# A change to a kernel

A Trainium2 kernel in raw Bass. Each change is traced through the code before it is run; then its result is given, and at the end why.

## The inputs

From the reference program:

~~~python
kernel_name = 'mk_flamingo_gated_d2_seqx_r8_c1a875'
~~~

The reference program's inputs, by name, type and shape:

~~~text
x: float32 [32, 128, 128]
ctx_1024: float32 [32, 128, 128]
g_xattn: float32 [2]
g_ffn: float32 [2]
L0_xattn_Wq: float32 [128, 128]
L0_xattn_bq: float32 [128]
L0_xattn_Wk: float32 [128, 128]
L0_xattn_bk: float32 [128]
L0_xattn_Wv: float32 [128, 128]
L0_xattn_bv: float32 [128]
L0_xattn_Wo: float32 [128, 128]
L0_xattn_bo: float32 [128]
L0_ffn_Wqkv: float32 [6, 128, 3072]
L0_ffn_q_scale: float32 [6, 64]
L0_ffn_k_scale: float32 [6, 64]
L0_ffn_Wo: float32 [6, 1024, 128]
L0_ffn_ln_g: float32 [6, 128]
L0_ffn_ln_b: float32 [6, 128]
L0_ffn_W1: float32 [6, 128, 682]
L0_ffn_b1: float32 [6, 682]
L0_ffn_W2: float32 [6, 341, 128]
L0_ffn_b2: float32 [6, 128]
L1_xattn_Wq: float32 [128, 128]
L1_xattn_bq: float32 [128]
L1_xattn_Wk: float32 [128, 128]
L1_xattn_bk: float32 [128]
L1_xattn_Wv: float32 [128, 128]
L1_xattn_bv: float32 [128]
L1_xattn_Wo: float32 [128, 128]
L1_xattn_bo: float32 [128]
L1_ffn_weight_q: int8 [128, 128]
L1_ffn_weight_scale: float32 [128]
L1_ffn_bias: float32 [128]
~~~

## The kernel

This version passes the check below. Parts that the changes do not touch are left out, as marked.

~~~python
from contextlib import ExitStack
import numpy as np
import concourse.bass as bass
from concourse import mybir
F32 = mybir.dt.float32
BF16 = mybir.dt.bfloat16
I32 = mybir.dt.int32
I8 = mybir.dt.int8
ALU = mybir.AluOpType
ACT = mybir.ActivationFunctionType
X = mybir.AxisListType.X
XY = mybir.AxisListType.XY
P = 128
NB, S, D = 32, 128, 128
GB = 4
GT = GB * S
NG = NB // GB
# ... lines 18 to 21 left out
DEPTH, HD, WIN = 6, 64, 32
HALF = HD // 2
INNER = H * HD
IT = INNER // P
# ... lines 26 to 28 left out
BANKS = 8
BANK = 512
PAIR = 2 * BANK
UNITS = DEPTH * NB
# ... lines 33 to 41 left out
NEAR = 2 * WIN
# ... lines 43 to 78 left out
class Banks:
    def __init__(self, n):
        self.free = [()] * n
    def fill(self, pe, i, *taken):
        for sem, count in self.free[i]:
            pe.wait_ge(sem, count)
        self.free[i] = taken
def build(nc, dram):
    stack = ExitStack()
    with stack:
        def sb(name, shape, dt=F32, where=stack):
            return where.enter_context(nc.sbuf_tensor(name, shape, dt))
        def sem(name):
            return stack.enter_context(nc.semaphore(name))
        psum = stack.enter_context(nc.psum_tensor("psum", [P, BANKS, BANK], F32))
# ... lines 94 to 113 left out
        def phase_gate(engine, phase):
# ... lines 115 to 120 stand in the diff
        x1_w = [sb(f"x1_w{n}", [P, D]) for n in "qkvo"]
        x1_vecs = sb("x1_vecs", [P, 4])
        x1_b = [x1_vecs[:, i:i + 1] for i in range(4)]
        wq8 = sb("f_wq8", [P, D // 4], I32)
        w_scale, f_bias = sb("f_w_scale", [P, D]), sb("f_bias", [P, D])
        w_qkv = sb("w_qkv", [P, NB * S])
        w_o = sb("w_o", [P, IT, D])
# ... lines 128 to 132 left out
        def first_attention():
            with ExitStack() as here:
                def tile(name, shape, dt=F32):
                    return sb(f"x0_{name}", shape, dt, here)
                w_q, w_k, w_v, w_o = (tile(n, [P, D]) for n in ("wq", "wk", "wv", "wo"))
                b_q, b_k = tile("bq", [P, 1]), tile("bk", [P, 1])
                b_k_part = tile("bk_part", [P, 4])
                b_v = tile("bv", [P, D])
                b_o, gated_b_o = tile("bo", [P, 1]), tile("gated_bo", [P, 1])
# ... lines 142 to 156 left out
            loaded, biases_made, pad_ready = sem("x0_loaded"), sem("x0_biases_made"), sem("x0_pad_ready")
            LOADED, BIASES = 16 * 8, 3
# ... lines 159 to 161 left out
            scored, maxed, exped = ([sem(f"x0_{k}{half}") for half in range(2)] for k in ("scored", "maxed", "exped"))
# ... lines 163 to 165 left out
            FIRST, LAST = -6, NB + 10
# ... lines 167 to 191 left out
            def pe(pe):
                banks = Banks(BANKS)
                pe.wait_ge(mean_ready, 1)
                pe.wait_ge(x_loaded, 16)
                def mean(g, x):
# ... lines 197 to 201 left out
                def variance(g, x):
                    i = bank_of["variance" + x, g]
                    banks.fill(pe, i, (ln_logged, nth_root[x, g]))
                    pe.wait_ge(ln_squared, nth_square[x, g])
                    pe.matmul(bank("variance" + x, g), mean_mat[:, :], spread[x][g % 2][:, :], start=True, stop=True).then_inc(ln_variance_made, 1)
# ... lines 207 to 210 left out
                def project_k(g):
# ... lines 212 to 218 left out
                def project_v(g):
# ... lines 220 to 228 left out
                def project_q(g):
                    banks.fill(pe, bank_of["q", g], (biased_act, ACT_BIASES * g + 3))
                    pe.wait_ge(ln_scaled, nth_scale["0", g])
                    pe.matmul(bank("q", g), w_q[:, :], group(y, g), start=True, stop=True).then_inc(q_projected, 1)
# ... lines 233 to 254 left out
                def mix(b):
# ... lines 256 to 264 left out
                def project_out(g):
                    banks.fill(pe, bank_of["out", g], (gated, g + 1))
                    pe.wait_ge(mix_copied, GB * g + GB)
                    pe.matmul(bank("out", g), w_o[:, :], mixedT[g % 2][:, :], start=True, stop=True).then_inc(out_made, 1)
# ... lines 269 to 283 left out
            def act(act):
# ... lines 285 to 287 left out
                def square(g, x):
                    act.wait_ge(ln_centred_made, nth_centre[x, g])
                    if g >= 2:
                        act.wait_ge(ln_scaled, nth_scale[x, g - 2])
                    act.activation(spread[x][g % 2][:, :], centred[x][g % 2][:, :], ACT.Square).then_inc(ln_squared, 1)
                def root(g, x):
                    act.wait_ge(ln_variance_made, nth_variance[x, g])
                    act.activation(spread[x][g % 2][:, :], bank("variance" + x, g), ACT.Ln, bias=eps[:, 0:1]).then_inc(ln_logged, 1)
                    act.wait_ge(ln_logged, nth_root[x, g])
                    act.activation(spread[x][g % 2][:, :], spread[x][g % 2][:, :], ACT.Exp, scale=-0.5).then_inc(ln_rooted, 1)
# ... lines 298 to 301 left out
                def bias_k(g, j):
# ... lines 303 to 306 left out
                    act.activation(keys[g % 2][:, j, :], bank("k", g), ACT.Identity, bias=b_k_part[:, j:j + 1],
                                   scale=head_parts[:, j:j + 1]).then_inc(biased_act, 1)
                @each(NB)
                @opening
                def bias_q(g):
                    act.wait_ge(q_projected, g + 1)
                    if g >= 2:
                        act.wait_ge(scored[1], GB * (g - 1))
                    act.activation(queries[g % 2][:, :], bank("q", g), ACT.Identity, bias=b_q[:, 0:1], scale=inv_root).then_inc(biased_act, 1)
# ... lines 316 to 331 left out
                def copy_mix(b):
# ... lines 333 to 339 left out
                def gate_out(g):
# ... lines 341 to 343 left out
                    act.activation(update[g % 2][:, :], bank("out", g), ACT.Identity, bias=gated_b_o[:, :],
                                   scale=gates[:, 0:1]).then_inc(gated, 1)
# ... lines 346 to 358 left out
            def dve(dve):
# ... lines 360 to 366 left out
                def centre(g, x):
                    dve.wait_ge(ln_mean_made, nth_mean[x, g])
                    if g >= 2:
                        dve.wait_ge(ln_scaled, nth_scale[x, g - 2])
                    dve.tensor_tensor(centred[x][g % 2][:, :], group(xres, g), bank("mean" + x, g), ALU.subtract).then_inc(ln_centred_made, 1)
# ... lines 372 to 374 left out
                def bias_k(g, j):
# ... lines 376 to 389 left out
                def row_maxima(b, half):
# ... lines 391 to 427 left out
            def pool(pool):
# ... lines 429 to 431 left out
                def scale(g, x):
                    pool.wait_ge(ln_rooted, nth_root[x, g])
                    if x == "f":
                        pool.wait_ge(q_projected, g + 1)
                    pool.tensor_tensor(group(y, g), centred[x][g % 2][:, :], spread[x][g % 2][:, :], ALU.mult).then_inc(ln_scaled, 1)
# ... lines 437 to 450 left out
                def add_out(g):
                    pool.wait_ge(gated, g + 1)
                    pool.tensor_tensor(group(xres, g), group(xres, g), update[g % 2][:, :], ALU.add).then_inc(added, 1)
                for step in range(FIRST, LAST):
                    scale_0(step - SCALE["0"])
                    add_out(step - 7)
                    scale_f(step - SCALE["f"])
                    weigh_values(step - 1)
# ... lines 459 to 464 stand in the diff
                def tile(name, shape, dt=F32):
                    return sb(name, shape, dt, here)
                rot = tile("rot", [P, 4, 2, HALF])
                def ring(name, n, shape, dt=F32):
                    return [tile(f"f0_{name}{i}", shape, dt) for i in range(n)]
                xs = ring("xs", 2, [P, GB, S])
                squares = ring("squares", 2, [P, PAIR])
                times_cos = ring("times_cos", 2, [P, PAIR])
                times_sin = ring("times_sin", 2, [P, PAIR])
# ... lines 474 to 482 stand in the diff
                turned_blocks = [nc.dram_tensor(f"turned_blocks{i}", (P, INNER), F32, kind="Internal").ap() for i in range(2)]
                blocks = w_qkv[:, 3 * INNER:].rearrange("p (k j i) -> p k j i", k=4, j=IT)
                probsT = ring("probsT", 2, [P, S // WIN, IT, WIN])
                (outT,) = ring("outT", 1, [P, IT, GT])
                (mlp_xs,) = ring("mlp_xs", 1, [P, GB, S])
                (centred,) = ring("centred", 1, [P, GT])
# ... lines 489 to 496 left out
            projected = [sem(f"projected_{k}") for k in "qkv"]
            v_copied, v_placed = sem("v_copied"), sem("v_placed")
            V_PLACED, P_PLACED = 16 * 4, 16 * 4
            squared, producted, summed, rotations, normalised, turned, copied = (
                [sem(f"{n}_{k}") for k in "qk"]
                for n in ("squared", "producted", "summed", "rotations", "normalised", "turned", "copied"))
            clamped, norm_logged, rnormed = sem("clamped"), sem("norm_logged"), sem("rnormed")
            scored, masked, maxed, lowered, exped = sem("scored"), sem("masked"), sem("maxed"), sem("lowered"), sem("exped")
# ... lines 505 to 509 left out
            variance_made, spread_logged, rooted, scaled, xn_ready = (
# ... lines 511 to 517 stand in the diff
            pair_of, turn = {}, 0
            for step in range(UNITS + LAST):
                for stage, lag, every in ROTATING:
                    u = step - lag
# ... lines 522 to 527 stand in the diff
            def load_qk(sp, layer, part):
                if layer:
                    sp.wait_ge(projected[part], NB * layer)
# ... lines 531 to 536 left out
            def load_v(sp, layer):
                if layer:
                    sp.wait_ge(projected[2], NB * layer)
                sp.dma_start(w_qkv[:, 2 * INNER:3 * INNER], dram["l_wqkv"][layer, :, 2 * INNER:]).then_inc(wv_loaded, 16)
            def load_out(sp, layer):
                if layer:
                    sp.wait_ge(out_made, 2 * NG * layer)
                sp.dma_start(w_o[:, :, :], dram["l_wo"][layer].rearrange("(t p) d -> p t d", p=P)).then_inc(wo_loaded, 16)
            def load_mlp(sp, layer):
                if layer:
                    sp.wait_ge(y_ready, NG * layer)
# ... lines 548 to 556 left out
            def place_v(u, sp):
# ... lines 558 to 583 left out
            def load_first(sp):
# ... lines 585 to 589 left out
            def sp(sp):
                for step in range(UNITS + LAST):
# ... lines 592 to 598 left out
                    if layer < DEPTH - 1 and into == NB - 2:
                        load_qk(sp, layer + 1, 0)
                    if 0 < layer < DEPTH and into == 5:
                        load_out(sp, layer)
                    if 0 < layer < DEPTH and into == 12:
# ... lines 604 to 612 stand in the diff
                    i = pair_of["qkv"[part], u]
                    banks.fill(pe, i, (producted[part] if part < 2 else v_copied, u + 1))
# ... lines 615 to 623 left out
                    mm.then_inc(projected[part], 1)
# ... lines 625 to 634 left out
                def scores(u):
# ... lines 636 to 639 left out
                    for t in range(IT):
                        for window in range(S // WIN):
                            these = slice(window * WIN, (window + 1) * WIN)
                            near = slice(max(window - 1, 0) * WIN, max(window + 1, 2) * WIN)
                            for j in range(2):
                                rows = slice(HD * j, HD * j + HD)
                                at = j * BANK + t * NEAR
# ... lines 647 to 652 left out
                def mix(u):
# ... lines 654 to 658 left out
                    for t in range(IT // 2):
                        for windows, source in ((slice(0, 2), 0), (slice(2, 3), 1), (slice(3, 4), 2)):
                            for c in range(2):
                                for half in range(2):
# ... lines 663 to 671 left out
                                    at = half * BANK + t * S
# ... lines 673 to 678 left out
                def project_out(n):
# ... lines 680 to 689 left out
                def mlp_mean(g):
                    i = pair_of["mean", g]
                    banks.fill(pe, i, (centred_made, g + 1))
                    pe.wait_ge(mlp_xs_ready, g + 1)
                    pe.matmul(pairs[i][:, 0:GT], mean_mat[:, :], mlp_x2, start=True, stop=True).then_inc(mean_made, 1)
                @each(UNITS)
                @closing
                def mlp_variance(g):
                    i = pair_of["variance", g]
                    banks.fill(pe, i, (spread_logged, g + 1))
                    pe.wait_ge(mlp_squared, g + 1)
                    pe.matmul(pairs[i][:, 0:GT], mean_mat[:, :], spread[:, :], start=True, stop=True).then_inc(variance_made, 1)
                @each(UNITS)
                @closing
                def mlp_up(g, t):
# ... lines 705 to 714 left out
                def mlp_down(g):
# ... lines 716 to 722 left out
                for step in range(UNITS + LAST):
# ... lines 724 to 729 left out
                    project_out(step - 6)
                    mlp_up(step - 11, 0)
                    mlp_mean(step - 7)
                    mlp_up(step - 11, 1)
                    mlp_variance(step - 10)
# ... lines 735 to 742 stand in the diff
                def exp_tables():
                    if not tables_at["exp"]:
                        act.preload_act_table_set("natural_log_exp_and_others")
# ... lines 746 to 752 left out
                def prepare(g):
                    if g >= NG:
                        act.wait_ge(y_ready, g - NG + 1)
                    if g >= 2:
                        for part in range(3):
                            act.wait_ge(projected[part], GB * (g - 1))
                    shifted(xs[g % 2], g).then_inc(xs_ready, 1)
                @each(UNITS)
                def copy_v(u):
                    act.wait_ge(projected[2], u + 1)
# ... lines 763 to 766 left out
                def square(u, part):
                    act.wait_ge(projected[part], u + 1)
                    if u >= 1:
                        act.wait_ge(summed[part], u)
                    act.activation(squares[part][:, :], pair("qk"[part], u), ACT.Square).then_inc(squared[part], 1)
# ... lines 772 to 794 left out
                def copy_mix(u):
# ... lines 796 to 802 left out
                def mlp_shift(g):
# ... lines 804 to 810 left out
                def mlp_square(g):
                    act.wait_ge(centred_made, g + 1)
                    if g >= 1:
                        act.wait_ge(scaled, g)
                    act.activation(spread[:, :], centred[:, :], ACT.Square).then_inc(mlp_squared, 1)
                @each(UNITS)
                @closing
                def mlp_log(g):
                    exp_tables()
                    act.wait_ge(variance_made, g + 1)
                    act.activation(spread[:, :], pair("variance", g)[:, 0:GT], ACT.Ln, bias=eps[:, 0:1]).then_inc(spread_logged, 1)
                @each(UNITS)
                @closing
                def mlp_root(g):
                    exp_tables()
                    act.wait_ge(spread_logged, g + 1)
                    act.activation(spread[:, :], spread[:, :], ACT.Exp, scale=-0.5).then_inc(rooted, 1)
                @each(UNITS)
                @closing
                def mlp_affine(g):
# ... lines 831 to 833 left out
                    if g % NG == 0:
                        act.wait_ge(mlp_loaded, MLP * (g // NG + 1))
                    act.activation(xn[:, :], centred[:, :], ACT.Identity, bias=v_ln[:, 1:2], scale=v_ln[:, 0:1]).then_inc(xn_ready, 1)
                @each(UNITS)
                @closing
                def mlp_gelu(g, t):
# ... lines 840 to 846 left out
                for step in range(-1, UNITS + LAST):
# ... lines 848 to 857 left out
                    mlp_log(step - 10)
                    mlp_root(step - 10)
                    mlp_gelu(step - 11, 0)
                    mlp_gelu(step - 11, 1)
# ... lines 862 to 869 stand in the diff
                        dve.wait_ge(q_and_k_loaded[i], QK * (layer + 1))
# ... lines 871 to 888 left out
                def sum_squares(u, part):
# ... lines 890 to 892 left out
                    dve.tensor_reduce(sumsq[u % 2][:, part * H:(part + 1) * H],
                                      squares[part][:, :].rearrange("p (s h d) -> p h s d", s=2, h=H), axis=XY,
                                      op=ALU.add).then_inc(summed[part], 1)
# ... lines 896 to 908 left out
                def row_maxima(u):
                    dve.wait_ge(masked, u + 1)
                    if u >= 2:
                        dve.wait_ge(lowered, u - 1)
                    dve.tensor_reduce(negmax[u % 2][:, :], probs[u % 3][:, :, :], axis=X, op=ALU.max, negate=True).then_inc(maxed, 1)
# ... lines 914 to 930 left out
                def add_out(n):
# ... lines 932 to 940 left out
                def mlp_centre(g):
                    dve.wait_ge(mean_made, g + 1)
                    if g >= 1:
                        dve.wait_ge(xn_ready, g)
                    dve.tensor_tensor(centred[:, :], mlp_x2, pair("mean", g)[:, 0:GT], ALU.subtract).then_inc(centred_made, 1)
                @each(UNITS)
                @closing
                def mlp_hidden(g, t):
                    o, n = FTILES[t]
                    dve.wait_ge(gelu_made, 3 * g + t + 1)
                    dve.scalar_tensor_tensor(gelu[0:n, t, :], pair(f"up{t}", g)[0:n, 0:GT], b_1[0:n, t:t + 1],
                                             gelu[0:n, t, :], ALU.add, ALU.mult).then_inc(hidden_made, 1)
                @each(UNITS)
                @closing
                def add_down(g):
                    dve.wait_ge(down_made, g + 1)
                    dve.wait_ge(y_mid, 2 * g + 2)
                    dve.scalar_tensor_tensor(group(y, g % NG), pair("down", g)[:, 0:GT], v_ln[:, 2:3], group(y, g % NG),
                                             ALU.add, ALU.add).then_inc(y_ready, 1)
                for step in range(UNITS + LAST):
# ... lines 961 to 969 left out
                    add_out(step - 6)
                    mlp_hidden(step - 11, 0)
                    add_down(step - 13)
                    sum_squares(step, 1)
                    mlp_hidden(step - 11, 1)
# ... lines 975 to 982 stand in the diff
                @each(UNITS)
                def lower(u):
                    pool.wait_ge(maxed, u + 1)
                    pool.tensor_tensor(probs[u % 3][:, :, :], probs[u % 3][:, :, :],
                                       negmax[u % 2][:, :].unsqueeze(2).broadcast_to([P, H, NEAR]), ALU.add).then_inc(lowered, 1)
# ... lines 988 to 993 left out
                def rotate(u, part):
# ... lines 995 to 997 left out
                    pool.tensor_tensor(rotated[u % 2][:, part].rearrange("p h (s d) -> p s h d", s=2),
                                       halves(times_cos[part][:, :]), halves(times_sin[part][:, :]), ALU.add).then_inc(rotations[part], 1)
# ... lines 1000 to 1008 left out
                def mlp_scale(g):
                    pool.wait_ge(rooted, g + 1)
                    pool.tensor_tensor(centred[:, :], centred[:, :], spread[:, :], ALU.mult).then_inc(scaled, 1)
                for step in range(UNITS + LAST):
# ... lines 1013 to 1015 left out
                    lower(step - 3)
# ... lines 1017 to 1025 stand in the diff
                    return sb(f"x1_{name}", shape, dt, here)
                b_k_part = tile("bk_part", [P, 4])
                gated_b_o = tile("gated_bo", [P, 1])
                ctx = w_qkv[:, :].rearrange("p (g n) -> p g n", g=NG)
                centred = [tile(f"centred{i}", [P, GT]) for i in range(2)]
                spread = [tile(f"spread{i}", [P, GT]) for i in range(2)]
                queries = [tile(f"queries{i}", [P, GT]) for i in range(2)]
# ... lines 1033 to 1038 stand in the diff
                probsT = [tile(f"probsT{i}", [P, H, S]) for i in range(2)]
# ... lines 1040 to 1046 stand in the diff
                stats = [tile(f"f_stats{i}", [P, GB, 6]) for i in range(2)]
                meanvar = [tile(f"f_meanvar{i}", [P, GB, 2]) for i in range(2)]
                rstd, amax, inv = ([tile(f"f_{n}{i}", [P, GB]) for i in range(2)] for n in ("rstd", "amax", "inv"))
                steps = [tile(f"f_steps{i}", [P, GB, D], BF16) for i in range(2)]
# ... lines 1051 to 1053 left out
            w_q, w_k, w_v, w_o = x1_w
            b_q, b_k, b_v, b_o = x1_b
            inv_root = float(XD) ** -0.5
            loaded, ctx_here, biases_made, pad_ready = sem("x1_loaded"), sem("x1_ctx_here"), sem("x1_biases_made"), sem("x1_pad_ready")
            out_bias_made, residual_added = sem("x1_out_bias_made"), sem("x1_residual_added")
            LOADED, BIASES = 16 * 11, 4
# ... lines 1060 to 1062 left out
            scored, maxed, exped, normalised = ([sem(f"x1_{k}{half}") for half in range(2)] for k in ("scored", "maxed", "exped", "normalised"))
# ... lines 1064 to 1078 left out
            steps_turned, steps_copied, multiplied = sem("f1_steps_turned"), sem("f1_steps_copied"), sem("f1_multiplied")
            scales_made, x_biased, rescaled, finished = (
# ... lines 1081 to 1087 stand in the diff
            bank_of, turn = {}, 0
            for step in range(FIRST, LAST):
# ... lines 1090 to 1102 left out
            def load_ctx(sp):
                sp.dma_start(w_qkv[:, :], dram["ctxT"]).then_inc(ctx_here, 16)
            def sp(sp):
                for g in range(NG):
                    sp.wait_ge(finished, g + 1)
                    sp.dma_start(dram["out"][g * GB:(g + 1) * GB].rearrange("b s d -> s b d"),
                                 result[g % 2][:, :, :]).then_inc(stored[g % 2], 16)
# ... lines 1110 to 1120 stand in the diff
                    banks.fill(pe, bank_of["mean", g], (ln_centred_made, before + g + 1))
                    pe.wait_ge(residual_added, g + 1)
                    pe.matmul(bank("mean", g), mean_mat[:, :], group(xres, g), start=True, stop=True).then_inc(ln_mean_made, 1)
                @each(NB)
                @opening
                def variance(g):
                    banks.fill(pe, bank_of["variance", g], (ln_logged, before + g + 1))
                    pe.wait_ge(ln_squared, before + g + 1)
                    pe.matmul(bank("variance", g), mean_mat[:, :], spread[g % 2][:, :], start=True, stop=True).then_inc(ln_variance_made, 1)
                @each(NB)
# ... lines 1131 to 1136 stand in the diff
                def project_v(g):
                    banks.fill(pe, bank_of["v", g], (v_placed, g + 1))
                    for i in range(GB):
                        mm = pe.matmul(bank("v", g)[:, i * D:(i + 1) * D], ctx[:, g, i * S:(i + 1) * S], w_v[:, :], start=True, stop=True)
                    mm.then_inc(v_projected, 1)
                @each(NB)
                @opening
                def project_q(g):
                    banks.fill(pe, bank_of["q", g], (biased_act, ACT_BIASES * g + 3))
                    pe.wait_ge(ln_scaled, before + g + 1)
                    pe.matmul(bank("q", g), w_q[:, :], group(y, g), start=True, stop=True).then_inc(q_projected, 1)
                @each(NB)
                def scores(b, half):
                    g, cols = b // GB, slice((b % GB) * S, (b % GB + 1) * S)
                    banks.fill(pe, 4 + 2 * half, (exped[half], b + 1))
# ... lines 1152 to 1159 stand in the diff
                                       keys[g % 2][rows, :, cols], start=True, stop=True, tile_position=(rows.start, 0))
                    mm.then_inc(scored[half], 1)
# ... lines 1162 to 1170 left out
                def mix(b):
                    i, v, at = bank_of["mix", b], vpad[b // GB % 2], (b % GB) * P
# ... lines 1173 to 1188 left out
                def project_out(g):
                    banks.fill(pe, bank_of["out", g], (gated, g + 1))
                    pe.wait_ge(mix_made, GB * g + GB)
                    pe.matmul(bank("out", g), w_o[:, :], mixedT[g % 2][:, :], start=True, stop=True).then_inc(out_made, 1)
# ... lines 1193 to 1211 left out
                def multiply(g):
                    banks.fill(pe, bank_of["mu", g], (rescaled, g + 1))
                    if g == 0:
                        pe.wait_ge(weights_made, WQ)
                    pe.wait_ge(steps_copied, g + 1)
# ... lines 1217 to 1223 stand in the diff
                    mean(step + 6)
# ... lines 1225 to 1230 left out
                    project_q(step + 1)
                    mix(step - 2)
                    transpose_weights(step - 1, 1)
                    project_k(step + 3)
# ... lines 1235 to 1243 stand in the diff
                    act.wait_ge(ln_centred_made, before + g + 1)
                    if g >= 2:
                        act.wait_ge(ln_scaled, before + g - 1)
                    act.activation(spread[g % 2][:, :], centred[g % 2][:, :], ACT.Square).then_inc(ln_squared, 1)
                @each(NB)
                @opening
                def root(g):
                    act.wait_ge(ln_variance_made, before + g + 1)
                    act.activation(spread[g % 2][:, :], bank("variance", g), ACT.Ln, bias=eps[:, 0:1]).then_inc(ln_logged, 1)
                    act.wait_ge(ln_logged, before + g + 1)
                    act.activation(spread[g % 2][:, :], spread[g % 2][:, :], ACT.Exp, scale=-0.5).then_inc(ln_rooted, 1)
                @each(NB)
                @opening
                def bias_k(g, j):
                    act.wait_ge(k_projected, g + 1)
                    act.wait_ge(biased_dve, DVE_BIASES * g + 2)
                    if g >= 2:
                        act.wait_ge(scored[1], GB * (g - 1))
                    act.activation(keys[g % 2][:, j, :], bank("k", g), ACT.Identity, bias=b_k_part[:, j:j + 1],
                                   scale=head_parts[:, j:j + 1]).then_inc(biased_act, 1)
                @each(NB)
                @opening
                def bias_q(g):
                    act.wait_ge(q_projected, g + 1)
                    if g >= 2:
                        act.wait_ge(scored[1], GB * (g - 1))
                    act.activation(queries[g % 2][:, :], bank("q", g), ACT.Identity, bias=b_q, scale=inv_root).then_inc(biased_act, 1)
                @each(NB)
                @opening
                def place_v(g):
# ... lines 1274 to 1299 left out
                def gate_out(g):
# ... lines 1301 to 1303 left out
                    act.activation(update[g % 2][:, :], bank("out", g), ACT.Identity, bias=gated_b_o[:, :],
                                   scale=gates[:, 1:2]).then_inc(gated, 1)
# ... lines 1306 to 1315 left out
                def row_root(g):
# ... lines 1317 to 1322 left out
                    act.activation(rstd[g % 2][:, :], rstd[g % 2][:, :], ACT.Exp, scale=-0.5).then_inc(rooted, 1)
                @each(NB)
                @opening
                def copy_steps(g):
                    act.wait_ge(steps_turned, g + 1)
# ... lines 1328 to 1334 stand in the diff
                    bias_q(step + 1)
                    invert_sums(step - 2)
                    exponentials(step, 1)
                    place_v(step + 2)
                    row_root(step - 9)
                    bias_k(step + 3, 2)
                    bias_k(step + 3, 3)
                    root(step + 5)
# ... lines 1343 to 1352 stand in the diff
                dve.wait_ge(loaded, LOADED)
                dve.tensor_scalar(b_q, b_q, inv_root, None, ALU.mult).then_inc(biases_made, 1)
                dve.tensor_scalar(b_k_part[:, :], head_parts, b_k, None, ALU.mult).then_inc(biases_made, 1)
                dve.wait_ge(out_bias_made, 1)
                dve.tensor_tensor(gated_b_o[:, :], psum[:, 7, 0:1], b_o, ALU.add).then_inc(biases_made, 1)
                dve.wait_ge(biases_made, 3)
                dve.tensor_tensor(gated_b_o[:, :], gated_b_o[:, :], gates[:, 1:2], ALU.mult).then_inc(biases_made, 1)
                dve.wait_ge(biases_made, BIASES)
                dve.tensor_copy(wq[:, :], wq8[:, :].bitcast(I8)).then_inc(weights_made, 1)
# ... lines 1362 to 1365 left out
                def centre(g):
                    dve.wait_ge(ln_mean_made, before + g + 1)
                    if g >= 2:
                        dve.wait_ge(ln_scaled, before + g - 1)
                    dve.tensor_tensor(centred[g % 2][:, :], group(xres, g), bank("mean", g), ALU.subtract).then_inc(ln_centred_made, 1)
                @each(NB)
                @opening
                def bias_k(g, j):
                    dve.wait_ge(k_projected, g + 1)
                    if g >= 2:
                        dve.wait_ge(scored[1], GB * (g - 1))
                    dve.tensor_scalar(keys[g % 2][:, j, :], bank("k", g), head_parts[:, j:j + 1], b_k_part[:, j:j + 1],
                                      ALU.mult, ALU.add).then_inc(biased_dve, 1)
                @each(NB)
                def row_maxima(b, half):
                    dve.wait_ge(scored[half], b + 1)
# ... lines 1382 to 1403 left out
                    dve.tensor_tensor(mixedT[g % 2][:, (b % GB) * S:(b % GB + 1) * S], bank("mix", b)[:, 0:S], rden[b % 2][:, :],
                                      ALU.mult).then_inc(mix_made, 1)
# ... lines 1406 to 1449 left out
                def rescale(g):
                    dve.wait_ge(multiplied, g + 1)
                    dve.wait_ge(scales_made, g + 1)
                    if g >= 2:
# ... lines 1454 to 1460 stand in the diff
                    row_scale(step - 11)
# ... lines 1462 to 1469 stand in the diff
                    row_stats(step - 9)
                    divide_mix(step - 2)
                    clip_weights(step - 1, 1)
                    bias_k(step + 3, 0)
                    row_maxima(step + 1, 0)
# ... lines 1475 to 1481 stand in the diff
                pool.memset(ones[:, :].rearrange("p (j n) -> p j n", j=4)[:, :, 0:XD], 1.0).then_inc(pad_ready, 1)
                @each(NB)
                @opening
                def scale(g):
                    pool.wait_ge(ln_rooted, before + g + 1)
                    pool.tensor_tensor(group(y, g), centred[g % 2][:, :], spread[g % 2][:, :], ALU.mult).then_inc(ln_scaled, 1)
# ... lines 1488 to 1495 left out
                def add_out(g):
                    pool.wait_ge(gated, g + 1)
                    pool.tensor_tensor(group(xres, g), group(xres, g), update[g % 2][:, :], ALU.add).then_inc(added, 1)
# ... lines 1499 to 1510 left out
                def row_scales_by_weight(g):
# ... lines 1512 to 1516 left out
                    pool.tensor_tensor(scales[g % 2][:, :, :], amax[g % 2][:, :].unsqueeze(2).broadcast_to([P, GB, D]),
                                       w_scale[:, :].unsqueeze(1).broadcast_to([P, GB, D]), ALU.mult).then_inc(scales_made, 1)
                @each(NB)
                @opening
                def bias_x(g):
# ... lines 1522 to 1526 left out
                    pool.tensor_tensor(xt_biased[g % 2][:, :, :], xt[g % 2][:, :, :], f_bias[:, :].unsqueeze(1).broadcast_to([P, GB, D]),
                                       ALU.add).then_inc(x_biased, 1)
                @each(NB)
                @opening
                def finish(g):
# ... lines 1532 to 1538 stand in the diff
                    row_scales_by_weight(step - 12)
                    normalise_rows(step - 9)
                    finish(step - 15)
                    add_out(step - 5)
                    bias_x(step - 12)
            return load_weights, load_ctx, sp, pe, act, dve, pool
        x1_load_weights, x1_load_ctx, x1_sp, x1_pe, x1_act, x1_dve, x1_pool = second_attention(2)
        block = stack.enter_context(nc.Block())
        @block.sync
        def _(sp):
# ... lines 1549 to 1553 left out
            f0_load(sp)
            x1_load_weights(sp)
            f0_sp(sp)
            x1_load_ctx(sp)
            x1_sp(sp)
# ... lines 1559 to 1573 stand in the diff
            dve.tensor_copy(ident_bf[:, :], ident).then_inc(masks_ready, 1)
# ... lines 1575 to 1589 stand in the diff
    c = np.arange(NEAR)[None, :]
# ... lines 1591 to 1593 left out
    half = np.arange(0, HD, 2, dtype=np.float32)
# ... lines 1595 to 1599 left out
    scale = base[None, :] ** power[:, None]
    cos, sin = np.cos(freqs), np.sin(freqs)
    both = []
# ... lines 1603 to 1652 left out
~~~

## The check

Each version is built for the chip and then run in the instruction-level simulator with its race detector on. The run must end, and the outputs must be finite and agree with the reference within bounds. A version can fail by a data race, a semaphore race, a deadlock, NaN or inf, wrong values, a read of memory that it has not written, or a refusal by the build. The simulator fills memory that was never written with NaN and refuses most reads of bytes that still belong to an earlier tile. The race detector takes semaphore waits and drains, with what follows from them, as order. Queue order serves between TensorE's matmuls and transposes, except in the row-tile case below; on another engine it does not order a compute instruction's write after an earlier compute instruction's read, whatever the distance. It also counts as data races, when nothing orders them, two engines on one PSUM bank and 32-partition quadrant, reads included; two matmuls from different row tiles of one tiling mode into one bank and quadrant; and two Pool instructions in which different Q7 cores both read or both write the same 16 partitions, the cores being counted from each operand's start partition. A wait on an engine's compute instruction covers its earlier compute instructions. Most reads of SBUF or PSUM bytes last written under another tensor's name are refused, padding included.

## Change 1, to the kernel above

~~~diff
--- before.py
+++ after.py
@@ -115,6 +115,9 @@
             engine.wait_ge(phase_over, 4 * phase)
         def phase_end(engine):
             engine.drain().then_inc(phase_over, 1)
+        def to_end(program):
+            for _ in program:
+                pass
         ln_mean_made, ln_centred_made, ln_squared = sem("ln_mean_made"), sem("ln_centred_made"), sem("ln_squared")
         ln_variance_made, ln_logged, ln_rooted, ln_scaled = (
             sem("ln_variance_made"), sem("ln_logged"), sem("ln_rooted"), sem("ln_scaled"))
@@ -459,6 +462,7 @@
                 phase_end(pool)
             return sp, pe, act, dve, pool
         x0_sp, x0_pe, x0_act, x0_dve, x0_pool = first_attention()
+        local_banks = Banks(BANKS // 2)
         def local_layers(phase):
             here = ExitStack()
             with here:
@@ -474,9 +478,9 @@
                 rotated = ring("rotated", 2, [P, 2, H, HD])
                 sumsq = ring("sumsq", 2, [P, 2 * H])
                 rnorm = ring("rnorm", 2, [P, 2 * H])
+                qkT = ring("qkT", 2, [P, 2, IT, S])
                 v = ring("v", 4, [P, 2, HALFV])
                 v_moved = ring("v_moved", 4, [P, 2, HALFV])
-                qkT = ring("qkT", 2, [P, 2, IT, S])
                 probs = ring("probs", 3, [P, H, NEAR])
                 negmax = ring("negmax", 2, [P, H])
                 rowsum = ring("rowsum", 2, [P, H])
@@ -511,7 +515,7 @@
                 sem("variance_made"), sem("spread_logged"), sem("rooted"), sem("scaled"), sem("xn_ready"))
             up_made, gelu_made, hidden_made, down_made, y_ready = (
                 sem("up_made"), sem("gelu_made"), sem("hidden_made"), sem("down_made"), sem("y_ready"))
-            LAST = 14
+            LAST, NG_ALL = 5, UNITS // GB
             ROTATING = (("q", 0, 1), ("up2", 13, GB), ("mix", 6, 1), ("k", 0, 1), ("v", 4, 1), ("scores", 2, 1), ("out", 6, 2),
                         ("up0", 11, GB), ("mean", 7, GB), ("up1", 11, GB), ("variance", 10, GB), ("down", 13, GB), ("kT", 1, 1),
                         ("qT", 1, 1))
@@ -522,6 +526,12 @@
                     if 0 <= u < UNITS and u % every == every - 1:
                         pair_of[stage, u // every] = turn % 4
                         turn += 1
+            for n, at in enumerate((("variance", NG_ALL - 2), ("mix", UNITS - 1), ("up0", NG_ALL - 2), ("out", UNITS // 2 - 1),
+                                    ("up1", NG_ALL - 2), ("up2", NG_ALL - 2), ("mean", NG_ALL - 1), ("down", NG_ALL - 2),
+                                    ("variance", NG_ALL - 1), ("up0", NG_ALL - 1), ("up1", NG_ALL - 1), ("up2", NG_ALL - 1),
+                                    ("down", NG_ALL - 1))):
+                assert at not in pair_of
+                pair_of[at] = 2 + n % 2
             def pair(stage, n):
                 return pairs[pair_of[stage, n]]
             halves = lambda t: t.rearrange("p (s h d) -> p s h d", s=2, h=H)
@@ -604,9 +614,9 @@
                         load_mlp(sp, layer)
                     store_probs(step - 4, sp)
                 sp.wait_ge(probs_placed, P_PLACED * UNITS)
-            def pe(pe):
+            def pe(pe, onward):
                 phase_gate(pe, phase)
-                banks = Banks(BANKS // 2)
+                banks = local_banks
                 @each(UNITS)
                 def project(u, part):
                     g = u // GB
@@ -735,8 +745,27 @@
                     mlp_down(step - 13)
                     transpose_qk(step - 1, 1)
                     transpose_qk(step - 1, 0)
+                last, before = UNITS - 1, UNITS - 1 - GB
+                mlp_variance(before)
+                mix(last)
+                next(onward)
+                mlp_up(before, 0)
+                next(onward)
+                project_out(last)
+                mlp_up(before, 1)
+                mlp_up(before, 2)
+                mlp_mean(last)
+                next(onward)
+                mlp_down(before)
+                mlp_variance(last)
+                next(onward)
+                mlp_up(last, 0)
+                mlp_up(last, 1)
+                next(onward)
+                mlp_up(last, 2)
+                mlp_down(last)
                 phase_end(pe)
-            def act(act):
+            def act(act, onward):
                 phase_gate(act, phase)
                 act.wait_ge(zeroed, 3)
                 tables_at = {"exp": False}
@@ -862,8 +891,29 @@
                     mlp_square(step - 9)
                     copy_qk(step - 1, 1)
                     copy_qk(step - 1, 0)
+                last, before = UNITS - 1, UNITS - 1 - GB
+                mlp_log(before)
+                mlp_root(before)
+                mlp_affine(before)
+                copy_mix(last)
+                next(onward)
+                mlp_gelu(before, 0)
+                mlp_shift(last)
+                mlp_gelu(before, 1)
+                mlp_gelu(before, 2)
+                next(onward)
+                mlp_square(last)
+                mlp_log(last)
+                mlp_root(last)
+                next(onward)
+                mlp_affine(last)
+                mlp_gelu(last, 0)
+                next(onward)
+                mlp_gelu(last, 1)
+                next(onward)
+                mlp_gelu(last, 2)
                 phase_end(act)
-            def dve(dve):
+            def dve(dve, onward):
                 phase_gate(dve, phase)
                 def start_layer(layer):
                     for i in range(2):
@@ -975,8 +1025,22 @@
                     row_sums(step - 4)
                     clamp_norms(step)
                     row_maxima(step - 2)
+                last, before = UNITS - 1, UNITS - 1 - GB
+                next(onward)
+                mlp_hidden(before, 0)
+                add_out(last)
+                mlp_hidden(before, 1)
+                mlp_centre(last)
+                mlp_hidden(before, 2)
+                next(onward)
+                add_down(before)
+                next(onward)
+                mlp_hidden(last, 0)
+                mlp_hidden(last, 1)
+                mlp_hidden(last, 2)
+                add_down(last)
                 phase_end(dve)
-            def pool(pool):
+            def pool(pool, onward):
                 phase_gate(pool, phase)
                 for t in (*xs, mlp_xs):
                     pool.memset(t[P // 2:, :, 0:1], 0.0).then_inc(zeroed, 1)
@@ -1017,9 +1081,18 @@
                     rotate(step, 0)
                     mlp_scale(step - 10)
                     normalise_probs(step - 4)
+                last, before = UNITS - 1, UNITS - 1 - GB
+                next(onward)
+                mlp_scale(before)
+                mlp_scale(last)
                 phase_end(pool)
-            return load_first, sp, pe, act, dve, pool
-        f0_load, f0_sp, f0_pe, f0_act, f0_dve, f0_pool = local_layers(1)
+            def queries_done(engine):
+                engine.wait_ge(scored, UNITS)
+                engine.wait_ge(projected[2], UNITS)
+            def y_final(engine, g):
+                engine.wait_ge(y_ready, NG * (DEPTH - 1) + g + 1)
+            return load_first, sp, pe, act, dve, pool, queries_done, y_final
+        f0_load, f0_sp, f0_pe, f0_act, f0_dve, f0_pool, queries_done, y_final = local_layers(1)
         def second_attention(phase):
             with ExitStack() as here:
                 def tile(name, shape, dt=F32):
@@ -1033,6 +1106,7 @@
                 keys = [tile(f"keys{i}", [P, 4, GT]) for i in range(2)]
                 vpad = [tile(f"vpad{i}", [P, 4 * GSTEP]) for i in range(2)]
                 ones = tile("ones", [P, 4 * (XPAD + XD)])
+                wq = tile("f_wq", [P, D], BF16)
                 expo = [tile(f"expo{i}", [P, H, S]) for i in range(2)]
                 negmax = [tile(f"negmax{i}", [P, H]) for i in range(2)]
                 total = [tile(f"total{i}", [P, H]) for i in range(2)]
@@ -1040,7 +1114,6 @@
                 rden = [tile(f"rden{i}", [P, S]) for i in range(2)]
                 mixedT = [tile(f"mixedT{i}", [P, GT]) for i in range(2)]
                 update = [tile(f"update{i}", [P, GT]) for i in range(2)]
-                wq = tile("f_wq", [P, D], BF16)
                 xt = [tile(f"f_xt{i}", [P, GB, D]) for i in range(2)]
                 xt_biased = [tile(f"f_xt_biased{i}", [P, GB, D]) for i in range(2)]
                 cen = [tile(f"f_cen{i}", [P, GB, D]) for i in range(2)]
@@ -1081,7 +1154,7 @@
                 sem("f1_scales_made"), sem("f1_x_biased"), sem("f1_rescaled"), sem("f1_finished"))
             stored = [sem(f"f1_stored{i}") for i in range(2)]
             before = 2 * NG
-            FIRST, LAST = -18, NB + 16
+            FIRST, LAST, EARLY = -18, NB + 16, 18
             ROTATING = (("t2", 2, 1), ("out", 6, GB), ("mean", -6, GB), ("t3", 2, 1), ("tx", 9, GB), ("mu", 14, GB), ("t0", 1, 1),
                         ("tq", 13, GB), ("q", -1, GB), ("mix", 2, 1), ("t1", 1, 1), ("k", -3, GB), ("variance", -5, GB),
                         ("v", -2, GB))
@@ -1110,11 +1183,12 @@
                 for i in range(2):
                     sp.wait_ge(stored[i], 16 * (NG // 2))
             def pe(pe):
-                phase_gate(pe, phase)
                 banks = Banks(BANKS)
+                for i in range(4):
+                    banks.free[i] = local_banks.free[i // 2]
                 pe.wait_ge(loaded, LOADED)
-                pe.wait_ge(ctx_here, 16)
-                pe.matmul(psum[:, 7, 0:1], w_o[:, :], b_v, start=True, stop=True).then_inc(out_bias_made, 1)
+                banks.fill(pe, 3, (biases_made, 3))
+                pe.matmul(psum[:, 3, 0:1], w_o[:, :], b_v, start=True, stop=True).then_inc(out_bias_made, 1)
                 @each(NB)
                 @opening
                 def mean(g):
@@ -1131,6 +1205,8 @@
                 @opening
                 def project_k(g):
                     banks.fill(pe, bank_of["k", g], (biased_dve, DVE_BIASES * g + 2), (biased_act, ACT_BIASES * g + 2))
+                    if g == 0:
+                        pe.wait_ge(ctx_here, 16)
                     pe.matmul(bank("k", g), w_k[:, :], ctx[:, g, :], start=True, stop=True).then_inc(k_projected, 1)
                 @each(NB)
                 @opening
@@ -1152,8 +1228,6 @@
                     if b % GB == 0 and half == 0:
                         pe.wait_ge(biased_act, ACT_BIASES * (g + 1))
                         pe.wait_ge(biased_dve, DVE_BIASES * (g + 1))
-                    if b == 0 and half == 1:
-                        pe.wait_ge(biases_made, BIASES)
                     for j in range(2):
                         rows = slice(32 * (2 * half + j), 32 * (2 * half + j) + 32)
                         mm = pe.matmul(psum[:, 4 + 2 * half + j, :].rearrange("p (r n) -> p r n", r=4), queries[g % 2][rows, cols],
@@ -1217,7 +1291,20 @@
                     for n in range(GB):
                         mm = pe.matmul(bank("mu", g)[:, n * D:(n + 1) * D], stepsT[g % 2][:, n * S:(n + 1) * S], wq[:, :], start=True, stop=True)
                     mm.then_inc(multiplied, 1)
-                for step in range(FIRST, LAST):
+                mean(0)
+                yield
+                variance(0)
+                yield
+                mean(GB)
+                yield
+                project_k(0)
+                project_v(0)
+                yield
+                project_q(0)
+                yield
+                phase_gate(pe, phase)
+                variance(GB)
+                for step in range(LAST):
                     scores(step, 0)
                     transpose_weights(step - 2, 2)
                     project_out(step - 6)
@@ -1235,9 +1322,6 @@
                     variance(step + 5)
                     project_v(step + 2)
             def act(act):
-                phase_gate(act, phase)
-                act.preload_act_table_set("natural_log_exp_and_others")
-                act.wait_ge(biases_made, BIASES)
                 @each(NB)
                 @opening
                 def square(g):
@@ -1328,7 +1412,24 @@
                     if g >= 2:
                         act.wait_ge(multiplied, g - 1)
                     act.copy(stepsT[g % 2][:, :], bank("tq", g)[:, 0:GT // 2].bitcast(BF16)).then_inc(steps_copied, 1)
-                for step in range(FIRST, LAST):
+                queries_done(act)
+                square(0)
+                yield
+                square(GB)
+                yield
+                root(0)
+                yield
+                act.wait_ge(biases_made, BIASES)
+                bias_k(0, 2)
+                yield
+                bias_k(0, 3)
+                yield
+                place_v(0)
+                bias_q(0)
+                phase_gate(act, phase)
+                act.preload_act_table_set("natural_log_exp_and_others")
+                root(GB)
+                for step in range(LAST):
                     exponentials(step, 0)
                     square(step + 6)
                     copy_steps(step - 13)
@@ -1343,10 +1444,11 @@
                     copy_x(step - 8)
                     gate_out(step - 5)
             def dve(dve):
-                phase_gate(dve, phase)
+                queries_done(dve)
                 @each(NB)
                 @opening
                 def residual(g):
+                    y_final(dve, g)
                     dve.scalar_tensor_tensor(group(xres, g), group(y, g), gates[:, 2:3], group(xres, g), ALU.mult,
                                              ALU.add).then_inc(residual_added, 1)
                 residual(0)
@@ -1454,7 +1556,20 @@
                         dve.wait_ge(stored[g % 2], 16 * (g // 2))
                     dve.tensor_tensor(result[g % 2][:, :, :], bank("mu", g).rearrange("p (b d) -> p b d", b=GB), scales[g % 2][:, :, :],
                                       ALU.mult).then_inc(rescaled, 1)
-                for step in range(FIRST, LAST):
+                residual(GB)
+                centre(0)
+                yield
+                centre(GB)
+                yield
+                bias_k(0, 0)
+                bias_k(0, 1)
+                residual(2 * GB)
+                yield
+                residual(3 * GB)
+                residual(4 * GB)
+                phase_gate(dve, phase)
+                row_maxima(0, 0)
+                for step in range(LAST):
                     clip_weights(step - 2, 2)
                     centre(step + 6)
                     clip_weights(step - 2, 3)
@@ -1462,8 +1577,7 @@
                     rescale(step - 14)
                     row_maxima(step, 1)
                     clip_weights(step - 1, 0)
-                    if step > FIRST:
-                        residual(step - FIRST)
+                    residual(step + EARLY)
                     invert(step, 0)
                     row_amax(step - 10)
                     quantise(step - 11)
@@ -1475,7 +1589,7 @@
                     invert(step, 1)
                     bias_k(step + 3, 1)
             def pool(pool):
-                phase_gate(pool, phase)
+                queries_done(pool)
                 for t in (*vpad, ones):
                     pool.memset(t[:, :], 0.0).then_inc(pad_ready, 1)
                 pool.wait_ge(pad_ready, PADS - 1)
@@ -1532,7 +1646,10 @@
                     pool.wait_ge(rescaled, g + 1)
                     pool.wait_ge(x_biased, g + 1)
                     pool.tensor_tensor(result[g % 2][:, :, :], result[g % 2][:, :, :], xt_biased[g % 2][:, :, :], ALU.add).then_inc(finished, 1)
-                for step in range(FIRST, LAST):
+                yield
+                scale(0)
+                phase_gate(pool, phase)
+                for step in range(LAST):
                     normalise(step, 0)
                     normalise(step, 1)
                     scale(step + 4)
@@ -1559,15 +1676,17 @@
         @block.tensor
         def _(pe):
             x0_pe(pe)
-            f0_pe(pe)
-            x1_pe(pe)
+            onward = x1_pe(pe)
+            f0_pe(pe, onward)
+            to_end(onward)
         @block.scalar
         def _(act):
             act.wait_ge(gates_loaded, 32)
             act.activation(gates[:, :], gates[:, :], ACT.Tanh).then_inc(gates_ready, 1)
             x0_act(act)
-            f0_act(act)
-            x1_act(act)
+            onward = x1_act(act)
+            f0_act(act, onward)
+            to_end(onward)
         @block.vector
         def _(dve):
             dve.wait_ge(consts_loaded, 16)
@@ -1575,15 +1694,17 @@
             for g in range(GB):
                 dve.tensor_copy(mask_past[:, g, :], consts[:, P + NEAR:2 * P + NEAR]).then_inc(masks_ready, 1)
             x0_dve(dve)
-            f0_dve(dve)
-            x1_dve(dve)
+            onward = x1_dve(dve)
+            f0_dve(dve, onward)
+            to_end(onward)
         @block.gpsimd
         def _(pool):
             pool.memset(mean_mat[:, :], 1.0 / D).then_inc(mean_ready, 1)
             pool.memset(eps[:, :], LN_EPS).then_inc(eps_made, 1)
             x0_pool(pool)
-            f0_pool(pool)
-            x1_pool(pool)
+            onward = x1_pool(pool)
+            f0_pool(pool, onward)
+            to_end(onward)
 def shape_constants():
     i = np.arange(S)[:, None]
     j = np.arange(S)[None, :]
~~~

### Trace

1. Hunks in the diff's order.
- `to_end` drains a generator. `local_banks = Banks(BANKS // 2)` becomes shared between the phases.
- The f0 tile `qkT` moves below `v`. `LAST` goes from 14 to 5, and `pair_of` gains 13 tail entries on pairs 2 and 3 (banks 4 to 7).
- f0 `pe`, `act`, `dve` and `pool` gain hand-written tails with `next(onward)`. `queries_done` and `y_final` are new.
- x1 `wq` moves up behind `ones`. `EARLY` is 18.
- x1 `pe` loses its early gate, inherits `local_banks.free`, and the output-bias matmul now writes `psum[:, 3, 0:1]`. The `ctx_here` wait moves into `project_k`, and the `biases_made` wait in `scores` goes.
- x1 `act`, `dve` and `pool` become generators with an early part. Their loops start at step 0, and the block bodies interleave them.

2. Does the shortened main loop plus tail cover every unit? UNITS = 192, so steps run 0 to 196.
- `mlp_variance(step - 10)` reaches unit 186, so group 45. The tail names 187 (group 46) and 191 (group 47).
- `mix` and `project_out` with lag 6 reach 190, and the tail gives 191 (n = 95).
- `mlp_mean` with lag 7 reaches 189, so group 46, and the tail gives 47. `mlp_down` with lag 13 reaches 183, so group 45, and the tail gives 46 and 47.
- The assertion `at not in pair_of` holds: ("variance", 46) would fall at step 197 and ("mean", 47) at 198, both outside.
- Coverage is complete in the printed stages.

3. Do the tail pairs follow PE issue order? variance46→2, mix191→3, up0 46→2, out95→3, up1 46→2, up2 46→3, mean47→2, down46→3, variance47→2, up0 47→3, up1 47→2, up2 47→3, down47→2. The PE tail issues in exactly this order, and `fill` waits on each former occupant's consumer.

4. Do yields match nexts? PE has 5 and 5, ACT 5 and 5, DVE 3 and 3, Pool 1 and 1. No `StopIteration` arises, and every x1 `phase_gate` is emitted after that engine's `phase_end`. The gate needs 8 increments, and none of the four drains waits on a gated instruction.

5. Does the removed negative range lose x1 work? Formerly `mean(step + 6)` over -18..-1 gave mean(0) and mean(4). The new text issues mean(0) and mean(GB). Variance, centre, square and root are likewise 0 and 4; k, v and q are 0. Residuals 0, 4, 8, 12 and 16 are explicit, and `residual(step + EARLY)` then meets 20 at step 2. `row_maxima(0, 0)` is present too.

6. Do early x1 tiles lie over live f0 tiles? H = 16 follows from `(s h d)` over 1024 with d = 32.
- f0 bytes: rot 1024, xs 4096, squares, cos and sin 24576, rotated 16384, sumsq and rnorm 512, which is 46592. With `qkT` 16384 it is 62976.
- x1: centred, spread and queries 12288, keys 16384. `vpad` depends on the unseen `GSTEP`. If that is near 512, everything through `wq` ends near 46 KB, below the end of `qkT`.
- `queries_done` waits `scored` ≥ 192 and `projected[2]` ≥ 192, so the readers of that range have finished. No fault is visible here.

7. Which PSUM banks do the early x1 instructions use? The rotation is over banks 0 to 3, as scores take 4 to 7. `banks.free[i] = local_banks.free[i // 2]` hands over pairs 0 and 1, whose last occupants come from the main loop. Bank 3 is filled with `(biases_made, 3)`, then written by `pe.matmul(psum[:, 3, 0:1], w_o[:, :], b_v, ...)`.

8. Who reads that matmul result? The DVE prologue between the two DVE hunks is untouched: after `dve.wait_ge(out_bias_made, 1)` it issues `dve.tensor_tensor(gated_b_o[:, :], psum[:, 7, 0:1], b_o, ALU.add)`. The DVE hunk ends at `residual(0)` and the next starts inside `rescale`, so this line keeps bank 7. The product lies in bank 3 and the read goes to bank 7.

9. What does bank 7 hold then, and who touches it? Pair 3 is banks 6 and 7. PE issues `mix(last)` on pair 3 right before the first `next(onward)`, with outputs at `half * BANK + t * S`; half = 1 is bank 7. The `out_bias_made` increment comes later on PE, so DVE is ordered behind the mix matmuls. ACT's `copy_mix(last)` evacuates the same pair. Its body is left out, but it is the consumer of a mix result spanning both halves.

10. Does anything order `copy_mix(last)` with the DVE read?
- DVE waits `queries_done`, `y_final`, `loaded` and `out_bias_made` before the read. PE's path to the increment is mix(191), then the fill of bank 3 (pair 1 consumers of main-loop stages). Nothing there consumes pair 3's mix 191.
- In the other direction, `copy_mix(last)` precedes ACT's first `next(onward)`, so it waits on no x1 semaphore. `add_out(last)` is later on DVE.
- The two reads of bank 7 are unordered. The Trainium skill's PSUM page makes two engines on one bank and quadrant a collision, reads against reads included, whatever the columns. The check counts it as a data race.

11. Is the value also wrong? `gated_b_o` would get column 0 of the mix data in place of `w_o`ᵀ·`b_v`, so every gated update would be off. That shows only in outputs, after the detector has spoken. The bytes are written PSUM, so no unwritten read arises.

12. Remaining places. DVE's three increments of `biases_made` let later users of bank 3 pass. ACT waits `biases_made` at BIASES before `bias_k(0, 2)`, which covers its later bias users. PE's `project_q(0)` waits on `scale(0)`, emitted on Pool after its drain. Pool reaches it once `mlp_scale(last)` has `rooted`, which ACT gives before `root(0)`. No cycle appears.

13. Weighing: the producer moved to bank 3 while the consumer still reads bank 7, a bank now in use by the f0 tail. The unordered DVE and ACT accesses are expected to be met first as a PSUM bank conflict. Wrong values stand behind it as the certain second fault. The forecast is a data race.

Verdict before the run: it fails with a data race (chance of passing: 3 in 100).

### Result

The version failed with a data race.

~~~text
PsumBankConflict: PSUM bank conflict (core 0): Activation READ(psum) and the earlier DVE READ(psum) both use PSUM bank 7, partitions 0-31, and nothing orders them: the earlier instruction is DVE instruction #2866 and engine Activation is only synchronized with DVE instructions through #2862.
Prior Instruction I-53572 : DVE TensorTensor wait:S[x1_out_bias_made]>=1 out=[dt.float32@x1_gated_bo_set:[[1, 128], [1, 1]]] in=[dt.float32@psum_set+3584:[[4096, 128], [1, 1]], dt.float32@x1_vecs_set+3:[[4, 128], [1, 1]]] op=AluOpType.add  update:S[x1_biases_made]++1
Current Instruction I-44946 : ACT TensorCopy wait:S[out_made]>=94 out=[dt.float32@f0_outT0_set+384:[[4096, 128], [512, 8], [1, 128]]] in=[dt.float32@psum_set+3072:[[4096, 128], [1, 1024]]]  update:S[mix_copied]++1
~~~

## Trying a fix

Steps 8 to 10 found this. DVE #2866 reads `psum_set+3584`, which is 7 * 512, so bank 7. The ACT read at `psum_set+3072` spans banks 6 and 7 and waits only for `out_made`. The DVE read must follow the matmul's output into bank 3, whose next fill already waits for it.

~~~diff
--- before.py
+++ after.py
@@ -1457,5 +1457,5 @@
                 dve.tensor_scalar(b_k_part[:, :], head_parts, b_k, None, ALU.mult).then_inc(biases_made, 1)
                 dve.wait_ge(out_bias_made, 1)
-                dve.tensor_tensor(gated_b_o[:, :], psum[:, 7, 0:1], b_o, ALU.add).then_inc(biases_made, 1)
+                dve.tensor_tensor(gated_b_o[:, :], psum[:, 3, 0:1], b_o, ALU.add).then_inc(biases_made, 1)
                 dve.wait_ge(biases_made, 3)
                 dve.tensor_tensor(gated_b_o[:, :], gated_b_o[:, :], gates[:, 1:2], ALU.mult).then_inc(biases_made, 1)
~~~

The wait for `out_bias_made` orders the read after the matmul, whose fill waited for pair 1's last consumer. The next user of bank 3 is `mean(GB)`, which waits for `biases_made` at 3, the increment of this very read. Wrong bias values go too. No count or space changes. What remains is a second fault in the overlapped tails that the first one hid, perhaps in tiles or left-out stages; the printed order shows none. Chance of passing: 86 in 100.

The patched version passed the check.

The run confirms that moving the read to bank 3 removes the conflict; nothing ran on a chip. The patch cures the fault and gives up no overlap. "waits only for `out_made`" overstates: the ACT line shows that wait, but `copy_mix` is left out, and the message has ACT synchronised with DVE through #2862. That `mean(GB)` is bank 3's next user rests likewise on left-out `bank_of` lines. No other place to mend shows.

## Why change 1 failed

The rule comes from the check and the PSUM page of the Trainium skill: two engines may not touch one bank and quadrant unordered, reads included.

In the passing kernel both lines used bank 7, and `phase_gate` on PE, ACT, DVE and Pool kept their x1 work behind f0's drains.

On a chip, overlapping reads raise `PSUM_COLLISION` and mostly return wrong data, by the same page; the wrong operand harms in any case (not run).

The trace in hindsight. Steps 8 to 10 decided it, and they hold. Step 1 has one slip of no consequence: in the listing `qkT` moves from below `v_moved` to above `v`, which is the order that step 6 counts. The wrong operand of step 11 is certain from the code, though no run shows its values; the patched version does not have it. Step 6 rested on an unseen `GSTEP`, step 9 on the left-out body of `copy_mix`; the message confirms the latter's 1024-column read. The patched version's pass settles, for the simulator, the doubts about yields, tail pairs, tile overlap and deadlock.

To carry over. When a scratch result moves to another PSUM bank, check that every reader moves with it; when a phase gate goes, check each fixed bank index against what the previous phase's tail still holds there.
